# A change to a kernel

A Trainium2 kernel in Tile for eight cores. Each change is traced through the code before it is run; then its result is given, and at the end why.

## The inputs

From the reference program:

~~~python
kernel_name = 'mk_seq_postln_d1_jaxref_r8_13f5da'
~~~

The reference program's inputs, by name, type and shape, before any split over the cores:

~~~text
L0_attn_hidden_states: bfloat16 [2, 512, 512]
L0_attn_w_in: bfloat16 [1284, 512]
L0_attn_conv_w: bfloat16 [768, 4]
L0_attn_conv_b: bfloat16 [768]
L0_attn_A_log: bfloat16 [4]
L0_attn_D: bfloat16 [4]
L0_attn_dt_bias: bfloat16 [4]
L0_attn_w_out: bfloat16 [512, 512]
L0_attn_ln1_w: bfloat16 [512]
L0_attn_ln2_w: bfloat16 [512]
L0_attn_gate_w: bfloat16 [1792, 512]
L0_attn_up_w: bfloat16 [1792, 512]
L0_attn_down_w: bfloat16 [512, 1792]
L0_ffn_w_gate: bfloat16 [8, 170, 64]
L0_ffn_w_up: bfloat16 [8, 170, 64]
L0_ffn_w_down: bfloat16 [8, 64, 170]
~~~

## The kernel

This version passes the check below. Parts that the changes do not touch are left out, as marked.

~~~python
from contextlib import ExitStack
import numpy as np
import concourse.bass as bass
import concourse.tile as tile
from concourse import mybir
from concourse.libnrt import ArmIdentity
from concourse.replica_groups import get_dma_mask_from_physical
F32 = mybir.dt.float32
BF16 = mybir.dt.bfloat16
ALU = mybir.AluOpType
ACT = mybir.ActivationFunctionType
EPS = 1e-5
_TRIPLES = [(1, 2, 3), (1, 4, 5), (1, 7, 6), (2, 4, 6), (2, 5, 7), (3, 4, 7), (3, 6, 5)]
def _oct_signs():
    s = np.zeros((8, 8, 8))
    s[0, 0, 0] = 1.0
    for i in range(1, 8):
        s[0, i, i] = 1.0
        s[i, 0, i] = 1.0
        s[i, i, 0] = -1.0
    for a, b, c in _TRIPLES:
        for x, y, z in ((a, b, c), (b, c, a), (c, a, b)):
            s[x, y, z] = 1.0
            s[y, x, z] = -1.0
    return [[int(s[i ^ k, i, k]) for k in range(8)] for i in range(8)]
SIGN = _oct_signs()
ARRIVALS = (2, 4, 6, 1, 3, 5, 7)
SG = ((1, 1), (1, -1), (-1, 1), (-1, -1))
def input_shard_spec():
    return {}
def kernel(tc, ins, outs):
    nc = tc.nc
    P = "L0_attn_"
    ins = {k: v[tuple(slice(None) for _ in v.shape)] for k, v in ins.items()}
    out_d = outs[0][:, :, :].flatten_outer_dims()
    x_d = ins[P + "hidden_states"].flatten_outer_dims()
    w_in = ins[P + "w_in"]
    HV = (slice(0, 256), slice(256, 512))
# ... lines 39 to 45 left out
    ):
        def ps(name, dt=F32):
            return pp.tile([128, 512 if dt == F32 else 1024], dt, name=name, tag="b")
        def mm(out, lhsT, rhs, start, stop, **kw):
            nc.tensor.matmul(out, lhsT=lhsT, rhs=rhs, start=start, stop=stop, **kw)
        def ts(out, in0, s1, op0=ALU.mult, s2=None, op1=None, eng=None):
            kw = {} if op1 is None else {"op1": op1}
            (eng or nc.vector).tensor_scalar(out=out, in0=in0, scalar1=s1, scalar2=s2, op0=op0, **kw)
        def tt(out, in0, in1, op, eng=None):
            (eng or nc.vector).tensor_tensor(out=out, in0=in0, in1=in1, op=op)
        def rsqrt(out, a, b):
            tt(out, a, b, ALU.add, eng=nc.gpsimd)
            tt(out, out, nhalf[:], ALU.pow, eng=nc.gpsimd)
        def stt(out, in0, scalar, in1, op0, op1, **kw):
            nc.vector.scalar_tensor_tensor(out=out, in0=in0, scalar=scalar, in1=in1, op0=op0, op1=op1, **kw)
        def act(out, in_, func, **kw):
            nc.scalar.activation(out=out, in_=in_, func=func, **kw)
        ctx.enter_context(tc.manual_schedule(engines={
            mybir.EngineType.PE, mybir.EngineType.Activation, mybir.EngineType.DVE, mybir.EngineType.Pool,
            mybir.EngineType.SP}))
        LNEXP = "natural_log_exp_and_others"
        nc.scalar.preload_act_table_set(LNEXP)
        psp = nc.sync.partition_id()
        pa = nc.scalar.partition_id()
        xs = [ap.tile([128, 512], BF16, name=f"x{s}") for s in range(4)]
        for s, eng, pid in ((3, nc.sync, psp), (1, nc.scalar, pa), (2, nc.sync, psp), (0, nc.scalar, pa)):
            chunk = (pid + (s + 5)) % 8
            eng.dma_start(out=xs[s][:], in_=x_d[bass.ds(chunk * 128, 128), :])
        ones = wp.tile([128, 128], BF16, name="ones")
        nc.vector.memset(ones[:], 1.0)
        par = {n: wp.tile([128, w], BF16, name="par" + n) for n, w in (("c", 512), ("1", 128), ("d", 512), ("2", 128))}
        for t in par.values():
            nc.vector.memset(t[:], 0.0)
        heat = wp.tile([128, 512], BF16, name="heat")
        nc.vector.memset(heat[:], 0.0)
        def warm(n, cols=512):
            heatp = ps("heatp")
            for _ in range(n):
                mm(heatp[:, 0:cols], ones[:], heat[:, 0:cols], True, True)
        ident = wp.tile([128, 128], BF16, name="ident")
        nc.gpsimd.affine_select(out=ident[:], in_=ones[:], pattern=[[-1, 128]], compare_op=ALU.is_equal,
                                fill=0.0, base=0, channel_multiplier=1)
        cw = wp.tile([128, 6, 4], BF16, name="cw")
        cb = wp.tile([128, 768], BF16, name="cb")
        half1 = wp.tile([128, 128], BF16, name="half1")
        hp = wp.tile([128, 3, 4], BF16, name="hp")
        nc.vector.memset(half1[:], 0.5)
        nc.vector.memset(cb[:], 0.0)
        later = wp.tile([128, 128], BF16, name="later")
        tri = wp.tile([128, 128], BF16, name="tri")
        nc.gpsimd.affine_select(out=later[:], in_=ones[:], pattern=[[-1, 128]], compare_op=ALU.is_gt,
                                fill=0.0, base=0, channel_multiplier=1)
        nc.gpsimd.affine_select(out=tri[:], in_=ones[:], pattern=[[1, 128]], compare_op=ALU.is_ge,
                                fill=0.0, base=0, channel_multiplier=-1)
        nc.gpsimd.dma_start(out=par["c"][0:6, :], in_=ins[P + "conv_w"].rearrange("(g p) j -> g (p j)", p=128))
        nc.gpsimd.dma_start(out=par["1"][0:4, :], in_=ins[P + "ln1_w"].rearrange("(k p) -> k p", p=128))
        nc.gpsimd.dma_start(out=par["d"][0:4, :], in_=w_in[1280:1284, :])
        nc.gpsimd.dma_start(out=hp[:, 0, :], in_=ins[P + "dt_bias"].unsqueeze(0).to_broadcast([128, 4]))
        nc.gpsimd.dma_start(out=hp[:, 1, :], in_=ins[P + "A_log"].unsqueeze(0).to_broadcast([128, 4]))
        nc.gpsimd.dma_start(out=cb[0:1, :], in_=ins[P + "conv_b"].unsqueeze(0))
        diag = wp.tile([128, 24, 128], BF16, name="diag")
        cwf = cw[:].rearrange("p g j -> p (g j)")
        def diags(lo, hi):
            nc.gpsimd.affine_select(
                out=diag[:, lo:hi, :], in_=cwf[:, lo:hi].unsqueeze(2).to_broadcast([128, hi - lo, 128]),
                pattern=[[0, hi - lo], [-1, 128]], compare_op=ALU.is_equal, fill=0.0, base=0, channel_multiplier=1)
        wbx = wp.tile([128, 4, 256], BF16, name="wbx")
        wdt = wp.tile([128, 4, 4], BF16, name="wdt")
        wc = wp.tile([128, 4, 512], BF16, name="wc")
        wz = wp.tile([128, 4, 512], BF16, name="wz")
        wo = wp.tile([128, 4, 512], BF16, name="wo")
        nc.sync.dma_start_transpose(out=wbx[:], in_=w_in[512:768, :])
        nc.sync.dma_start_transpose(out=wc[:], in_=w_in[768:1280, :])
        nc.sync.dma_start_transpose(out=wz[:], in_=w_in[0:512, :])
        nc.sync.dma_start_transpose(out=wo[:], in_=ins[P + "w_out"][:, :])
        GR = [(0, 4), (4, 3), (7, 4), (11, 3)]
        wg = [wp.tile([128, 4, 896], BF16, name=f"wg{i}") for i in range(2)]
        wu = [wp.tile([128, 4, 896], BF16, name=f"wu{i}") for i in range(2)]
        wd = [wp.tile([128, 7, 512], BF16, name=f"wd{i}") for i in range(2)]
        for i in range(2):
            nc.sync.dma_start_transpose(out=wg[i][:], in_=ins[P + "gate_w"][i * 896:(i + 1) * 896, :])
            nc.sync.dma_start_transpose(out=wu[i][:], in_=ins[P + "up_w"][i * 896:(i + 1) * 896, :])
        for i in range(2):
            nc.sync.dma_start_transpose(out=wd[i][:], in_=ins[P + "down_w"][:, i * 896:(i + 1) * 896])
        og = wp.tile([85, 8, 128], BF16, name="og")
        ou = wp.tile([85, 8, 128], BF16, name="ou")
        oh = [wp.tile([85, 2, 512], BF16, name=f"oh{c}") for c in range(2)]
        def split_rows(c):
            nc.gpsimd.tensor_copy(out=oh[c][:].rearrange("p h (j d) -> p j h d", d=64),
                                  in_=(og, ou)[c][:].rearrange("p j (h d) -> p j h d", h=2))
        od = wp.tile([128, 4, 170], BF16, name="od")
        def load_up(t, n, lo, eng):
            eng.dma_start(out=t[:, lo:lo + 4, :], in_=ins[n].rearrange("j (p h) d -> p j (h d)", h=2)[:, lo:lo + 4, :])
        def load_down(lo, eng):
            eng.dma_start(out=od[:, lo:lo + 2, :],
                                in_=ins["L0_ffn_w_down"].rearrange("(a j) o d -> (j o) a d", j=2)[:, lo:lo + 2, :])
        pv = nc.vector.partition_id()
        steps = wp.tile([128, 7], F32, name="steps")
        nc.vector.memset(steps[:, 0:3], 0.0)
        nc.vector.memset(steps[:, 3:7], 1.0)
        mask = wp.tile([128, 4], F32, name="mask")
        nc.vector.tensor_copy(out=mask[:], in_=steps[:, bass.ds(pv % 4, 4)])
        eps1 = wp.tile([128, 1], F32, name="eps1")
        nc.vector.memset(eps1[:], EPS)
        every = ap.tile([128, 8, 512], BF16, name="every")
        sums = ap.tile([128, 3], F32, name="sums")
        nc.vector.memset(sums[:], 0.0)
        onesf = wp.tile([128, 128], F32, name="onesf")
        nc.vector.memset(onesf[:], 1.0)
        sgn = wp.tile([128, 2], F32, name="sgn")
# ... lines 156 to 159 left out
        xpre = ap.tile([128, 515], BF16, name="xpre")
        bpre = ap.tile([128, 515], BF16, name="bpre")
        cpre = ap.tile([128, 4, 131], BF16, name="cpre")
        nc.vector.memset(xpre[:, 0:3], 0.0)
        nc.vector.memset(bpre[:, 0:3], 0.0)
        Am = ap.tile([128, 8, 128], BF16, name="Am")
        Ar = ap.tile([128, 4, 128], BF16, name="Ar")
        odp = wp.tile([128, 4, 256], BF16, name="odp")
        nc.vector.memset(Ar[:], 0.0)
        nc.vector.memset(odp[:], 0.0)
        ss = ap.tile([128, 4], F32, name="ss")
        r1 = ap.tile([128, 4], F32, name="r1")
        junk = ap.tile([128, 512], F32, name="junk")
        junkv = ap.tile([128, 512], BF16, name="junkv")
        dg = wp.tile([128, 4, 128], BF16, name="dg")
        xtp = [ps("xt_ps") for k in range(5)]
        warm(8)
        def square(s, eng):
            if eng is nc.scalar:
                act(junk[:], xs[s][:], ACT.Square, accum_out=ss[:, s:s + 1])
            else:
                stt(junkv[:], xs[s][:], 1.0, xs[s][:], ALU.mult, ALU.mult, accum_out=ss[:, s:s + 1])
        ln1f = wp.tile([128, 4], F32, name="ln1f")
        xT = ap.tile([128, 4, 512], BF16, name="xT")
        def rscale(lo, hi):
            act(r1[:, lo:hi], ss[:, lo:hi], ACT.Ln, scale=1.0 / 512, bias=eps1[:])
            act(r1[:, lo:hi], r1[:, lo:hi], ACT.Exp, scale=-0.5)
        def diag_r(s):
            ts(dg[:, s, :], ident[:], r1[:, s:s + 1], ALU.mult, mask[:, s:s + 1], ALU.mult)
        def scaled_t(s):
            for k in range(4):
                mm(xtp[4 if s == 0 and k > 1 else s][:, k * 128:(k + 1) * 128], xs[s][:, k * 128:(k + 1) * 128], dg[:, s, :], True, True)
        def evac(s, eng, ks=(0, 1, 2, 3)):
            o = slice(s * 128, s * 128 + 128)
            if eng is nc.vector:
                n = len(ks)
                tt(xT[:, ks[0]:ks[0] + n, o], xtp[s][:, ks[0] * 128:(ks[0] + n) * 128].rearrange("p (k t) -> p k t", t=128),
                   ln1f[:, ks[0]:ks[0] + n].unsqueeze(2).to_broadcast([128, n, 128]), ALU.mult)
            else:
                for k in ks:
                    act(xT[:, k, o], xtp[s or 4][:, k * 128:(k + 1) * 128], ACT.Copy, scale=ln1f[:, k:k + 1])
        square(3, nc.scalar)
        square(1, nc.vector)
        rscale(3, 4)
        square(2, nc.scalar)
        diag_r(3)
        scaled_t(3)
        wdp = ps("wdp")
        for k in range(4):
            mm(wdp[:, k * 4:k * 4 + 4], par["d"][:, k * 128:(k + 1) * 128], ident[:, 0:4], True, True)
        mm(wdp[:, 16:20], par["1"][:], ident[:, 0:4], True, True)
        cr = par["c"][:].rearrange("g (p j) -> g j p", j=4)
        for j in range(4):
            mm(wdp[:, 24 + j * 6:30 + j * 6], cr[:, j, :], ident[:, 0:6], True, True)
        warm(3)
        square(0, nc.vector)
        rscale(1, 3)
        nc.scalar.copy(out=ln1f[:], in_=wdp[:, 16:20])
        nc.scalar.mul(out=cw[:].rearrange("p g j -> p j g"), in_=wdp[:, 24:48].rearrange("p (j g) -> p j g", j=4), mul=0.5)
        nc.scalar.copy(out=wdt[:].rearrange("p k h -> p (k h)"), in_=wdp[:, 0:16])
        nc.gpsimd.dma_start(out=hp[:, 2, :], in_=ins[P + "D"].unsqueeze(0).to_broadcast([128, 4]))
        nc.gpsimd.dma_start(out=par["2"][0:4, :], in_=ins[P + "ln2_w"].rearrange("(k p) -> k p", p=128))
        load_up(og, "L0_ffn_w_gate", 0, nc.gpsimd)
        diags(0, 8)
        diags(8, 24)
        load_up(ou, "L0_ffn_w_up", 0, nc.gpsimd)
        rscale(0, 1)
        for s in (2, 1, 0):
            diag_r(s)
            scaled_t(s)
        evac(3, nc.scalar)
        evac(2, nc.vector)
        evac(1, nc.vector)
        evac(0, nc.vector, (0, 1))
        evac(0, nc.scalar, (2, 3))
        load_up(og, "L0_ffn_w_gate", 4, nc.scalar)
        negA = wp.tile([128, 4], F32, name="negA")
        act(negA[:], hp[:, 1, :], ACT.Exp)
        dtp = ps("dtp")
        xp, bp = ps("xp"), ps("bp")
        for s in (3, 2, 1, 0):
            rows = slice(s * 128, (s + 1) * 128)
            for k in range(4):
                mm(dtp[:, s * 4:s * 4 + 4], xT[:, k, rows], wdt[:, k, :], k == 0, k == 3)
            for g, t in ((0, xp), (1, bp)):
                for k in range(4):
                    mm(t[:, rows], wbx[:, k, g * 128:(g + 1) * 128], xT[:, k, rows], k == 0, k == 3)
        v = ap.tile([128, 4, 4], F32, name="v")
        nv = ap.tile([128, 4, 4], F32, name="nv")
        dt = ap.tile([128, 4, 4], F32, name="dt")
        dtm = ap.tile([128, 4, 4], F32, name="dtm")
        a = ap.tile([128, 4, 4], F32, name="a")
        nA = wp.tile([128, 4, 4], F32, name="nA")
        ab = ap.tile([128, 16], BF16, name="ab")
        alo = ap.tile([128, 16], BF16, name="alo")
        af = a[:].rearrange("p s h -> p (s h)")
        stt(nA[:], mask[:].unsqueeze(2).to_broadcast([128, 4, 4]), -1.0, negA[:].unsqueeze(1).to_broadcast([128, 4, 4]),
            ALU.mult, ALU.mult)
        tt(v[:], dtp[:, 0:16].rearrange("p (s h) -> p s h", s=4), hp[:, 0, :].unsqueeze(1).to_broadcast([128, 4, 4]), ALU.add)
        stt(nv[:], v[:], -1.0, v[:], ALU.mult, ALU.min)
        act(nv[:], nv[:], ACT.Exp)
        act(nv[:], nv[:], ACT.Ln, bias=1.0)
        nc.scalar.preload_act_table_set("exp_and_others")
        stt(dt[:], v[:], 0.0, nv[:], ALU.max, ALU.add)
        tt(a[:], dt[:], nA[:], ALU.mult)
        aU = [ap.tile([128, 4, 128], BF16, name=f"aU{i}") for i in range(2)]
        nc.vector.tensor_copy(out=ab[:], in_=af)
        tt(alo[:], af, ab[:], ALU.subtract)
        for i, t in enumerate((ab, alo)):
            nc.gpsimd.affine_select(
                out=aU[i][:], in_=t[:, 12:16].unsqueeze(2).to_broadcast([128, 4, 128]),
                pattern=[[0, 4], [1, 128]], compare_op=ALU.is_ge, fill=0.0, base=0, channel_multiplier=-1)
        dI = wp.tile([128, 4, 128], BF16, name="dI")
        nc.gpsimd.affine_select(
            out=dI[:], in_=hp[:, 2, :].unsqueeze(2).to_broadcast([128, 4, 128]),
            pattern=[[0, 4], [-1, 128]], compare_op=ALU.is_equal, fill=0.0, base=0, channel_multiplier=1)
        load_up(ou, "L0_ffn_w_up", 4, nc.gpsimd)
        nc.vector.tensor_copy(out=xpre[:, 3:515], in_=xp[:])
        nc.scalar.copy(out=bpre[:, 3:515], in_=bp[:])
        tt(dtm[:], dt[:], mask[:].unsqueeze(2).to_broadcast([128, 4, 4]), ALU.mult)
        ln2f = wp.tile([128, 4], F32, name="ln2f")
        mm(dtp[:, 16:20], par["2"][:], ident[:, 0:4], True, True)
        nc.scalar.copy(out=ln2f[:], in_=dtp[:, 16:20])
        cps = [ps("c_ps") for hh in range(2)]
        for hh in range(2):
            for h in range(2):
                for k in range(4):
                    hd_ = hh * 2 + h
                    mm(cps[hh][:, h * 131:(h + 1) * 131], wc[:, k, hd_ * 128:(hd_ + 1) * 128], xT[:, k, 381:512], k == 0, k == 3)
        nc.vector.tensor_copy(out=cpre[:, 0:2, :], in_=cps[0][:, 0:262].rearrange("p (h q) -> p h q", h=2))
        nc.scalar.copy(out=cpre[:, 2:4, :], in_=cps[1][:, 0:262].rearrange("p (h q) -> p h q", h=2))
        sc = ap.tile([128, 3], F32, name="sc")
        tht = ap.tile([128, 6], F32, name="tht")
        sud = ap.tile([128, 1], F32, name="sud")
        isud = ap.tile([128, 1], F32, name="isud")
        raw = {n: wp.tile([128, w], BF16, name="raw" + n) for n, w in (("1", 1360), ("m", 512), ("r", 512))}
        low = {n: wp.tile([128, w], BF16, name="low" + n) for n, w in (("1", 1360), ("m", 512), ("r", 512))}
        nhalf = wp.tile([128, 1], F32, name="nhalf")
        nc.vector.memset(nhalf[:], -0.5)
        W1 = {sg: wp.tile([128, 4, 340], BF16, name=f"W1{n}") for n, sg in enumerate(SG)}
        Wm = {sg: wp.tile([128, 8, 64], BF16, name=f"Wm{n}") for n, sg in enumerate((1, -1))}
        Wr = {sg: wp.tile([128, 8, 64], BF16, name=f"Wr{n}") for n, sg in enumerate(SG)}
        def sum_parts():
            part = ap.tile([128, 3, 3], BF16, name="part")
            rest = ap.tile([128, 3], F32, name="rest")
            nc.vector.tensor_copy(out=part[:, 0, :], in_=sums[:])
            tt(rest[:], sums[:], part[:, 0, :], ALU.subtract)
            nc.vector.tensor_copy(out=part[:, 1, :], in_=rest[:])
            tt(part[:, 2, :], rest[:], part[:, 1, :], ALU.subtract)
            return part
        def scales(part):
            tot = ps("tot")
            for i in range(3):
                mm(tot[:, 0:3], ones[:], part[:, i, :], i == 0, i == 2)
            ts(sc[:], tot[:, 0:3], 1.0 / 87040)
            ts(tht[:, 0:3], sc[:], 0.5)
            ts(tht[:, 3:6], sc[:], -0.5)
            tt(sud[:], sc[:, 1:2], sc[:, 2:3], ALU.mult)
            nc.vector.reciprocal(out=isud[:], in_=sud[:])
        def rows_down():
            wf = od[:].rearrange("p a (q h) -> p a h q", h=2)
            cp = nc.gpsimd.tensor_copy
            cp(out=odp[:, :, 0:85], in_=wf[:, :, 0, :])
            cp(out=odp[:, :, 85:128], in_=wf[:, :, 1, 0:43])
            for o in (128, 192):
                cp(out=odp[:, :, o:o + 42], in_=wf[:, :, 1, 43:85])
        def oct_up(a_):
            o = ps("ot_ps", BF16)
            for c in range(2):
                for half in range(2):
                    n = 2 * c + half
                    nc.tensor.transpose(o[:, n * 86:n * 86 + 85],
                                        oh[c][:, half, a_ * 128:(a_ + 1) * 128], ident[0:85, 0:85])
            return o
        def oct_down(blk):
            t = ps("dt_ps", BF16)
            for a_ in range(4):
                nc.tensor.transpose(t[:, a_ * 128:(a_ + 1) * 128], odp[:, a_, blk * 128:(blk + 1) * 128], ident[:])
            return t
        def ternary(out, n, c, view=None, eng=None):
            v = view or (lambda t: t)
            ts(v(low[n][:]), v(raw[n][:]), tht[:, 3 + c:4 + c], ALU.is_lt, eng=eng)
            ts(v(out), v(raw[n][:]), tht[:, c:c + 1], ALU.is_gt, eng=eng)
        def ev_act(o, i):
            nc.scalar.copy(out=o, in_=i)
        def ev_dve(o, i):
            nc.vector.tensor_copy(out=o, in_=i)
        def flat(t):
            return t[:].rearrange("p j d -> p (j d)")
        xt = ap.tile([128, 4, 128], BF16, name="xt")
        bt = ap.tile([128, 3, 128], BF16, name="bt")
        bT = ap.tile([128, 128], BF16, name="bT")
        cT = ap.tile([128, 512], BF16, name="cT")
        xcp = ps("xc_ps")
        for s in range(4):
            o = xcp[:, s * 128:(s + 1) * 128]
            for j in range(4):
                mm(o, xpre[:, s * 128 + j:s * 128 + j + 128], diag[:, j, :], j == 0, False)
            mm(o, half1[:], cb[:, 0:128], False, True)
        wsp = ps("wsp")
        for i, t in enumerate((ab, alo)):
            mm(wsp[:, 0:12], later[:], t[:, 0:12], i == 0, False)
            mm(wsp[:, 0:8], ones[:], t[:, 4:12], False, False)
            mm(wsp[:, 0:4], ones[:], t[:, 8:12], False, i == 1)
        segp = ps("segp")
        csp = ps("csp")
        aUf = [t[:].rearrange("p h q -> p (h q)") for t in aU]
        mm(segp[:], later[:], aUf[0], True, False)
        mm(segp[:], later[:], aUf[1], False, True)
        mm(csp[:], ones[:], aUf[0], True, False)
        mm(csp[:], ones[:], aUf[1], False, True)
        bcp = ps("bc_ps")
        o = bcp[:, 384:512]
        for j in range(4):
            mm(o, diag[:, 4 + j, :], bpre[:, 384 + j:512 + j], j == 0, False)
        mm(o, cb[:, 128:256], half1[:], False, True)
        for s in range(3):
            o = bcp[:, s * 128:(s + 1) * 128]
            for j in range(4):
                mm(o, bpre[:, s * 128 + j:s * 128 + j + 128], diag[:, 4 + j, :], j == 0, False)
            mm(o, half1[:], cb[:, 128:256], False, True)
        ccp = [ps("cc_ps") for _ in range(2)]
        for h in range(4):
            o = ccp[h // 2][:, (h % 2) * 128:(h % 2) * 128 + 128]
            for j in range(4):
                mm(o, diag[:, 8 + h * 4 + j, :], cpre[:, h, j:j + 128], j == 0, False)
            mm(o, cb[:, 256 + h * 128:384 + h * 128], half1[:], False, True)
        zt = [ps("z_ps") for _ in range(2)]
        def zproj(hs):
            for h in hs:
                for k in range(4):
                    mm(zt[h // 2][:, (h % 2) * 128:(h % 2) * 128 + 128], wz[:, k, h * 128:(h + 1) * 128], xT[:, k, 384:512], k == 0, k == 3)
        wt = ap.tile([128, 12], F32, name="wt")
        L = ap.tile([128, 4, 128], BF16, name="L")
        Lf = L[:].rearrange("p h q -> p (h q)")
        E = ap.tile([128, 512], BF16, name="E")
        th = ap.tile([128, 512], F32, name="th")
        junkb = ap.tile([128, 1024], BF16, name="junkb")
        act(junkb[0:85, :], og[:].rearrange("p j e -> p (j e)"), ACT.Abs, accum_out=sums[0:85, 0:1])
        act(th[:], xcp[:], ACT.Tanh)
        stt(xt[:].rearrange("p s c -> p (s c)"), th[:], 1.0, xcp[:], ALU.add, ALU.mult)
        act(wt[:], wsp[:, 0:12], ACT.Exp)
        tt(wt[:], wt[:], dtm[:].rearrange("p s h -> p (s h)")[:, 0:12], ALU.mult)
        xw = ap.tile([128, 3, 4, 128], BF16, name="xw")
        tt(xw[:, 0], xt[:, 0, :].unsqueeze(1).to_broadcast([128, 4, 128]),
           wt[:, 0:4].unsqueeze(2).to_broadcast([128, 4, 128]), ALU.mult, eng=nc.gpsimd)
        split_rows(0)
        load_down(0, nc.gpsimd)
        act(Lf, segp[:], ACT.Exp)
        act(E[:], csp[:], ACT.Exp)
        nc.scalar.preload_act_table_set("silu_and_others")
        for s in (2, 1):
            for h in range(4):
                ts(xw[:, s, h, :], xt[:, s, :], wt[:, s * 4 + h:s * 4 + h + 1])
        act(bt[:].rearrange("p s c -> p (s c)"), bcp[:, 0:384], ACT.Silu, scale=2.0)
        act(bT[:], bcp[:, 384:512], ACT.Silu, scale=2.0)
        for h in range(4):
            stt(L[:, h, :], L[:, h, :], dt[:, 3, h:h + 1], tri[:], ALU.mult, ALU.mult)
        stp = ps("stp")
        for n, s in enumerate((2, 0, 1)):
            mm(stp[:], bt[:, s, :], xw[:, s, :, :].rearrange("p h c -> p (h c)"), n == 0, n == 2)
        cE = ap.tile([128, 512], BF16, name="cE")
        att = ap.tile([128, 512], BF16, name="att")
        prev = ap.tile([128, 512], BF16, name="prev")
        zs = ap.tile([128, 512], F32, name="zs")
        yz = ap.tile([128, 512], BF16, name="yz")
# ... lines 426 to 433 left out
        nc.scalar.copy(out=prev[:], in_=stp[:])
# ... lines 435 to 450 left out
        for hf in range(2):
# ... lines 452 to 454 left out
        ssa = ap.tile([128, 2], F32, name="ssa")
        r2 = ap.tile([128, 1], F32, name="r2")
        h2 = ap.tile([128, 512], BF16, name="h2")
# ... lines 458 to 464 left out
        h2T = ap.tile([128, 4, 128], BF16, name="h2T")
# ... lines 466 to 468 left out
        for k in range(4):
            nc.tensor.transpose(h2p[k // 2][:, (k % 2) * 128:(k % 2) * 128 + 128], h2[:, k * 128:(k + 1) * 128], ident[:])
        for k in (0, 2, 1, 3):
            o = h2p[k // 2][:, (k % 2) * 128:(k % 2) * 128 + 128]
            if k < 2:
                ts(h2T[:, k, :], o, ln2f[:, k:k + 1])
            else:
                act(h2T[:, k, :], o, ACT.Copy, scale=ln2f[:, k:k + 1])
        for a_ in range(4):
            (ev_dve if a_ % 2 else ev_act)(
                raw["1"][:, a_ * 340:(a_ + 1) * 340].rearrange("p (n c) -> p n c", n=4),
                ots[a_][:, 0:344].rearrange("p (n c) -> p n c", n=4)[:, :, 0:85])
        mp = hps
        def mlp_up(i):
            m0, n = GR[i]
            gt, ut = ps("g_ps"), ps("u_ps")
            for w, t in ((wg, gt), (wu, ut)):
                for m in range(m0, m0 + n):
                    for k in range(4):
                        mm(t[:, (m - m0) * 128:(m - m0 + 1) * 128], w[m // 7][:, k, (m % 7) * 128:(m % 7) * 128 + 128], h2T[:, k, :],
                           k == 0, k == 3)
            return gt, ut
        def mlp_down(groups, hf):
            for i in groups:
                m0, n = GR[i]
                for m in range(n):
                    q = m0 + m
                    mm(mp[hf][:, 0:256], ams[i][:, m * 128:(m + 1) * 128], wd[q // 7][:, q % 7, HV[hf]], False, q == 13,
                       skip_group_check=True)
        def mlp_act(i):
            n = GR[i][1] * 128
            sg = ap.tile([128, 512], F32, name="sg", bufs=2)
            act(sg[:, 0:n], gu_[i][0][:, 0:n], ACT.Silu)
            return sg
        def mlp_mul(i, sg):
            n = GR[i][1] * 128
            am = ap.tile([128, 512], BF16, name="am", bufs=4)
            tt(am[:, 0:n], gu_[i][1][:, 0:n], sg[:, 0:n], ALU.mult)
            return am
        gu_ = [mlp_up(0)]
        for i in range(2):
            mm(hps[i][:, 0:256], ident[:], xs[3][:, HV[i]], False, False, skip_group_check=True)
        act(junkb[:, 0:680], od[:].rearrange("p a d -> p (a d)"), ACT.Abs, accum_out=sums[:, 2:3])
        part = sum_parts()
        rows_down()
# ... lines 514 to 525 left out
        ev_act(raw["m"][:], dm[:, 0:512])
        ternary(flat(Wr[1, 1]), "r", 2, eng=nc.gpsimd)
        tt(flat(Wr[1, 1]), flat(Wr[1, 1]), low["r"][:], ALU.subtract, eng=nc.gpsimd)
        ams = [mlp_mul(0, sg)]
        gu_.append(mlp_up(1))
        sg = mlp_act(1)
        tt(w1[1, 1], w1[1, 1], low["1"][:], ALU.subtract)
        ams.append(mlp_mul(1, sg))
        ts(w1[1, -1], w1[1, 1], sgn[:, 0:1])
        act(w1[-1, 1], w1[1, 1], ACT.Copy, scale=sgn[:, 1:2])
        gu_.append(mlp_up(2))
        sg = mlp_act(2)
        ternary(flat(Wm[1]), "m", 2)
        tt(flat(Wm[1]), flat(Wm[1]), low["m"][:], ALU.subtract)
        ams.append(mlp_mul(2, sg))
        ts(flat(Wm[-1]), flat(Wm[1]), -1.0)
        gu_.append(mlp_up(3))
        sg = mlp_act(3)
        ams.append(mlp_mul(3, sg))
        act(w1[-1, -1], w1[1, 1], ACT.Copy, scale=-1.0)
        mlp_down((0, 1), 0)
        mlp_down((0, 1), 1)
        mlp_down((2, 3), 0)
        mlp_down((2, 3), 1)
        def moments(name, halves):
            st = ap.tile([128, 2, 6], F32, name=name + "st")
            for i in range(2):
                nc.vector.bn_stats(out=st[:, i, :], in_=halves(i))
            mv = ap.tile([128, 2], F32, name=name + "mv")
            nc.vector.bn_aggr(out=mv[:], in_=st[:].rearrange("p i s -> p (i s)"))
            return mv
        mv1 = moments("l1", lambda i: mp[i][:, 0:256])
        rs1 = ap.tile([128, 1], F32, name="rs1")
        scg = ap.tile([128, 1], F32, name="scg")
        unit = ap.tile([128, 1], F32, name="unit")
        unit2 = ap.tile([128, 1], F32, name="unit2")
        lnu = ap.tile([128, 1], F32, name="lnu")
        x2b = ap.tile([128, 512], BF16, name="x2b")
        x2s = ap.tile([128, 512], BF16, name="x2s")
        xq = ap.tile([128, 512], BF16, name="xq")
        x2T = [ap.tile([128, 512], BF16, name=f"x2T{i}") for i in range(2)]
        warm(4)
        def transpose_x2(src, dst):
            for i in range(2):
                t = ps("x2_ps", BF16)
                for m in (2 * i, 2 * i + 1):
                    nc.tensor.transpose(t[:, (m % 2) * 128:(m % 2) * 128 + 128], src[:, m * 128:(m + 1) * 128], ident[:])
                if i:
                    act(dst[:, HV[i]], t[:, 0:256], ACT.Copy, scale=-1.0)
                else:
                    ev_dve(dst[:, HV[i]], t[:, 0:256])
# ... lines 577 to 590 left out
        amT = ap.tile([128, 8, 128], BF16, name="amT")
        arT = ap.tile([128, 4, 128], BF16, name="arT")
        fp = [ps("fp") for _ in range(2)]
        started = [False, False]
        def gate_up(k, between=None):
# ... lines 596 to 603 left out
            sg = ap.tile([128, 170], F32, name="osg", bufs=2)
# ... lines 605 to 608 left out
            tt(Ar[:, k // 2, (k % 2) * 64:(k % 2) * 64 + 42], t[:, 298:340], sg[:, 128:170], ALU.mult)
        def trans(src, dst, evac):
            t = ps("at_ps", BF16)
            nc.tensor.transpose(t[:, 0:128], src, ident[:])
            evac(dst, t[:, 0:128])
        def down(lhs, w, last=False, hfs=(0, 1)):
            for hf in hfs:
                for k in range(4 * hf, 4 * hf + 4):
                    mm(fp[hf][:, (k % 4) * 64:(k % 4) * 64 + 64], lhs, w(k), not started[hf], last and k % 4 == 3,
                       skip_group_check=True)
                    started[hf] = True
        def residual():
            for hf in range(2):
                mm(fp[hf][:, 0:256], ident[:], xq[:, HV[hf]], False, False, skip_group_check=True)
        def down_main(i, hfs=(0, 1)):
            down(amT[:, i, :], lambda k: Wm[SIGN[i][k]][:, i ^ k, :], hfs=hfs)
        def down_rem(m, last=False, hfs=(0, 1)):
            down(arT[:, m, :], lambda k: Wr[SIGN[2 * m][k], SIGN[2 * m + 1][k]][:, (2 * m) ^ k, :], last, hfs)
        def tmain(k, evac=None):
            trans(Am[:, k, :], amT[:, k, :], evac or (ev_dve if k % 2 else ev_act))
        def trem(m, evac=ev_dve):
            trans(Ar[:, m, :], arT[:, m, :], evac)
        gate_up(0)
# ... lines 632 to 666 left out
        for hf in range(2):
            down_main(7, hfs=(hf,))
            down_rem(3, last=True, hfs=(hf,))
        mine = ap.tile([128, 512], BF16, name="mine")
        mv2 = moments("l2", lambda i: fp[i][:, 0:256])
        rs2 = ap.tile([128, 1], F32, name="rs2")
        cen = ap.tile([128, 512], F32, name="cen")
        act(rs2[:], mv2[:, 1:2], ACT.Ln, scale=unit2[:], bias=eps1[:])
        act(rs2[:], rs2[:], ACT.Exp, scale=-0.5, bias=lnu[:])
        for hf in range(2):
# ... lines 677 to 697 left out
~~~

## The check

Each version is built for the chip and then run in the instruction-level simulator with its race detector on. The run must end, and the outputs must be finite and agree with the reference within bounds. A version can fail by a data race, a semaphore race, a deadlock, NaN or inf, wrong values, a read of memory that it has not written, or a refusal by the build. The simulator fills memory that was never written with NaN and refuses most reads of bytes that still belong to an earlier tile. Tile gives a tile its slot at its first write; tiles of one tag take their slots in the order in which the code first writes them, while other ready work may be reordered; a deadlock over slots is found when the kernel is built.

## Change 1, to the kernel above

~~~diff
--- before.py
+++ after.py
@@ -65,17 +65,19 @@
             mybir.EngineType.SP}))
         LNEXP = "natural_log_exp_and_others"
         nc.scalar.preload_act_table_set(LNEXP)
-        psp = nc.sync.partition_id()
+        wbx = wp.tile([128, 4, 256], BF16, name="wbx")
+        nc.sync.dma_start_transpose(out=wbx[:], in_=w_in[512:768, :])
         pa = nc.scalar.partition_id()
+        pg = nc.gpsimd.partition_id()
         xs = [ap.tile([128, 512], BF16, name=f"x{s}") for s in range(4)]
-        for s, eng, pid in ((3, nc.sync, psp), (1, nc.scalar, pa), (2, nc.sync, psp), (0, nc.scalar, pa)):
+        for s, eng, pid in ((3, nc.scalar, pa), (2, nc.gpsimd, pg), (1, nc.scalar, pa), (0, nc.gpsimd, pg)):
             chunk = (pid + (s + 5)) % 8
             eng.dma_start(out=xs[s][:], in_=x_d[bass.ds(chunk * 128, 128), :])
         ones = wp.tile([128, 128], BF16, name="ones")
         nc.vector.memset(ones[:], 1.0)
         par = {n: wp.tile([128, w], BF16, name="par" + n) for n, w in (("c", 512), ("1", 128), ("d", 512), ("2", 128))}
-        for t in par.values():
-            nc.vector.memset(t[:], 0.0)
+        for n in ("1", "d", "c", "2"):
+            nc.vector.memset(par[n][:], 0.0)
         heat = wp.tile([128, 512], BF16, name="heat")
         nc.vector.memset(heat[:], 0.0)
         def warm(n, cols=512):
@@ -98,8 +100,8 @@
         nc.gpsimd.affine_select(out=tri[:], in_=ones[:], pattern=[[1, 128]], compare_op=ALU.is_ge,
                                 fill=0.0, base=0, channel_multiplier=-1)
         nc.gpsimd.dma_start(out=par["c"][0:6, :], in_=ins[P + "conv_w"].rearrange("(g p) j -> g (p j)", p=128))
-        nc.gpsimd.dma_start(out=par["1"][0:4, :], in_=ins[P + "ln1_w"].rearrange("(k p) -> k p", p=128))
-        nc.gpsimd.dma_start(out=par["d"][0:4, :], in_=w_in[1280:1284, :])
+        nc.scalar.dma_start(out=par["1"][0:4, :], in_=ins[P + "ln1_w"].rearrange("(k p) -> k p", p=128))
+        nc.scalar.dma_start(out=par["d"][0:4, :], in_=w_in[1280:1284, :])
         nc.gpsimd.dma_start(out=hp[:, 0, :], in_=ins[P + "dt_bias"].unsqueeze(0).to_broadcast([128, 4]))
         nc.gpsimd.dma_start(out=hp[:, 1, :], in_=ins[P + "A_log"].unsqueeze(0).to_broadcast([128, 4]))
         nc.gpsimd.dma_start(out=cb[0:1, :], in_=ins[P + "conv_b"].unsqueeze(0))
@@ -109,24 +111,23 @@
             nc.gpsimd.affine_select(
                 out=diag[:, lo:hi, :], in_=cwf[:, lo:hi].unsqueeze(2).to_broadcast([128, hi - lo, 128]),
                 pattern=[[0, hi - lo], [-1, 128]], compare_op=ALU.is_equal, fill=0.0, base=0, channel_multiplier=1)
-        wbx = wp.tile([128, 4, 256], BF16, name="wbx")
         wdt = wp.tile([128, 4, 4], BF16, name="wdt")
         wc = wp.tile([128, 4, 512], BF16, name="wc")
         wz = wp.tile([128, 4, 512], BF16, name="wz")
         wo = wp.tile([128, 4, 512], BF16, name="wo")
-        nc.sync.dma_start_transpose(out=wbx[:], in_=w_in[512:768, :])
         nc.sync.dma_start_transpose(out=wc[:], in_=w_in[768:1280, :])
         nc.sync.dma_start_transpose(out=wz[:], in_=w_in[0:512, :])
         nc.sync.dma_start_transpose(out=wo[:], in_=ins[P + "w_out"][:, :])
         GR = [(0, 4), (4, 3), (7, 4), (11, 3)]
         wg = [wp.tile([128, 4, 896], BF16, name=f"wg{i}") for i in range(2)]
         wu = [wp.tile([128, 4, 896], BF16, name=f"wu{i}") for i in range(2)]
-        wd = [wp.tile([128, 7, 512], BF16, name=f"wd{i}") for i in range(2)]
+        WD = (10, 4)
+        wd = [wp.tile([128, n, 512], BF16, name=f"wd{i}") for i, n in enumerate(WD)]
         for i in range(2):
             nc.sync.dma_start_transpose(out=wg[i][:], in_=ins[P + "gate_w"][i * 896:(i + 1) * 896, :])
             nc.sync.dma_start_transpose(out=wu[i][:], in_=ins[P + "up_w"][i * 896:(i + 1) * 896, :])
-        for i in range(2):
-            nc.sync.dma_start_transpose(out=wd[i][:], in_=ins[P + "down_w"][:, i * 896:(i + 1) * 896])
+        for i, c0 in enumerate((0, WD[0] * 128)):
+            nc.sync.dma_start_transpose(out=wd[i][:], in_=ins[P + "down_w"][:, c0:c0 + WD[i] * 128])
         og = wp.tile([85, 8, 128], BF16, name="og")
         ou = wp.tile([85, 8, 128], BF16, name="ou")
         oh = [wp.tile([85, 2, 512], BF16, name=f"oh{c}") for c in range(2)]
@@ -172,78 +173,79 @@
         junk = ap.tile([128, 512], F32, name="junk")
         junkv = ap.tile([128, 512], BF16, name="junkv")
         dg = wp.tile([128, 4, 128], BF16, name="dg")
-        xtp = [ps("xt_ps") for k in range(5)]
+        xtp = {s: ps("xt_ps", BF16) for s in (2, 1)}
+        own = [ps("own_ps") for _ in range(2)]
+        xtp[0] = ps("xt_ps", BF16)
         warm(8)
-        def square(s, eng):
-            if eng is nc.scalar:
-                act(junk[:], xs[s][:], ACT.Square, accum_out=ss[:, s:s + 1])
-            else:
-                stt(junkv[:], xs[s][:], 1.0, xs[s][:], ALU.mult, ALU.mult, accum_out=ss[:, s:s + 1])
         ln1f = wp.tile([128, 4], F32, name="ln1f")
         xT = ap.tile([128, 4, 512], BF16, name="xT")
-        def rscale(lo, hi):
-            act(r1[:, lo:hi], ss[:, lo:hi], ACT.Ln, scale=1.0 / 512, bias=eps1[:])
-            act(r1[:, lo:hi], r1[:, lo:hi], ACT.Exp, scale=-0.5)
-        def diag_r(s):
-            ts(dg[:, s, :], ident[:], r1[:, s:s + 1], ALU.mult, mask[:, s:s + 1], ALU.mult)
-        def scaled_t(s):
+        r3 = ap.tile([128, 1], F32, name="r3")
+        nc.vector.memset(r1[:, 3:4], 1.0)
+        def square(s):
+            act(junk[:], xs[s][:], ACT.Square, accum_out=ss[:, s:s + 1])
+        def rscale(out, lo, hi):
+            act(out, ss[:, lo:hi], ACT.Ln, scale=1.0 / 512, bias=eps1[:])
+            act(out, out, ACT.Exp, scale=-0.5)
+        def diag_r(s, r_):
+            ts(dg[:, s, :], ident[:], r_, ALU.mult, mask[:, s:s + 1], ALU.mult)
+        def plain_t(s):
             for k in range(4):
-                mm(xtp[4 if s == 0 and k > 1 else s][:, k * 128:(k + 1) * 128], xs[s][:, k * 128:(k + 1) * 128], dg[:, s, :], True, True)
-        def evac(s, eng, ks=(0, 1, 2, 3)):
-            o = slice(s * 128, s * 128 + 128)
-            if eng is nc.vector:
-                n = len(ks)
-                tt(xT[:, ks[0]:ks[0] + n, o], xtp[s][:, ks[0] * 128:(ks[0] + n) * 128].rearrange("p (k t) -> p k t", t=128),
-                   ln1f[:, ks[0]:ks[0] + n].unsqueeze(2).to_broadcast([128, n, 128]), ALU.mult)
-            else:
-                for k in ks:
-                    act(xT[:, k, o], xtp[s or 4][:, k * 128:(k + 1) * 128], ACT.Copy, scale=ln1f[:, k:k + 1])
-        square(3, nc.scalar)
-        square(1, nc.vector)
-        rscale(3, 4)
-        square(2, nc.scalar)
-        diag_r(3)
-        scaled_t(3)
+                nc.tensor.transpose(xtp[s][:, k * 128:(k + 1) * 128], xs[s][:, k * 128:(k + 1) * 128], ident[:])
+        def evac(s, src, ks):
+            n = len(ks)
+            tt(xT[:, ks[0]:ks[0] + n, s * 128:s * 128 + 128], src.rearrange("p (k t) -> p k t", t=128),
+               ln1f[:, ks[0]:ks[0] + n].unsqueeze(2).to_broadcast([128, n, 128]), ALU.mult)
+        square(3)
+        rscale(r3[:], 3, 4)
+        square(2)
         wdp = ps("wdp")
+        mm(wdp[:, 16:20], par["1"][:], ident[:, 0:4], True, True)
+        nc.vector.tensor_copy(out=ln1f[:], in_=wdp[:, 16:20])
+        plain_t(2)
+        plain_t(1)
+        evac(2, xtp[2][:, 0:512], (0, 1, 2, 3))
         for k in range(4):
             mm(wdp[:, k * 4:k * 4 + 4], par["d"][:, k * 128:(k + 1) * 128], ident[:, 0:4], True, True)
-        mm(wdp[:, 16:20], par["1"][:], ident[:, 0:4], True, True)
-        cr = par["c"][:].rearrange("g (p j) -> g j p", j=4)
-        for j in range(4):
-            mm(wdp[:, 24 + j * 6:30 + j * 6], cr[:, j, :], ident[:, 0:6], True, True)
-        warm(3)
-        square(0, nc.vector)
-        rscale(1, 3)
-        nc.scalar.copy(out=ln1f[:], in_=wdp[:, 16:20])
-        nc.scalar.mul(out=cw[:].rearrange("p g j -> p j g"), in_=wdp[:, 24:48].rearrange("p (j g) -> p j g", j=4), mul=0.5)
-        nc.scalar.copy(out=wdt[:].rearrange("p k h -> p (k h)"), in_=wdp[:, 0:16])
+        plain_t(0)
+        diag_r(3, r3[:])
+        for k in range(4):
+            mm(own[k // 2][:, (k % 2) * 128:(k % 2) * 128 + 128], xs[3][:, k * 128:(k + 1) * 128], dg[:, 3, :], True, True)
+        evac(1, xtp[1][:, 0:512], (0, 1, 2, 3))
+        square(1)
+        for k in (2, 3):
+            act(xT[:, k, 384:512], own[1][:, (k - 2) * 128:(k - 1) * 128], ACT.Copy, scale=ln1f[:, k:k + 1])
+        evac(3, own[0][:, 0:256], (0, 1))
+        evac(0, xtp[0][:, 0:512], (0, 1, 2, 3))
+        nc.vector.tensor_copy(out=wdt[:].rearrange("p k h -> p (k h)"), in_=wdp[:, 0:16])
+        square(0)
+        rscale(r1[:, 0:3], 0, 3)
         nc.gpsimd.dma_start(out=hp[:, 2, :], in_=ins[P + "D"].unsqueeze(0).to_broadcast([128, 4]))
         nc.gpsimd.dma_start(out=par["2"][0:4, :], in_=ins[P + "ln2_w"].rearrange("(k p) -> k p", p=128))
         load_up(og, "L0_ffn_w_gate", 0, nc.gpsimd)
-        diags(0, 8)
-        diags(8, 24)
         load_up(ou, "L0_ffn_w_up", 0, nc.gpsimd)
-        rscale(0, 1)
-        for s in (2, 1, 0):
-            diag_r(s)
-            scaled_t(s)
-        evac(3, nc.scalar)
-        evac(2, nc.vector)
-        evac(1, nc.vector)
-        evac(0, nc.vector, (0, 1))
-        evac(0, nc.scalar, (2, 3))
         load_up(og, "L0_ffn_w_gate", 4, nc.scalar)
         negA = wp.tile([128, 4], F32, name="negA")
         act(negA[:], hp[:, 1, :], ACT.Exp)
         dtp = ps("dtp")
         xp, bp = ps("xp"), ps("bp")
-        for s in (3, 2, 1, 0):
+        for s in (2, 1, 3, 0):
             rows = slice(s * 128, (s + 1) * 128)
-            for k in range(4):
-                mm(dtp[:, s * 4:s * 4 + 4], xT[:, k, rows], wdt[:, k, :], k == 0, k == 3)
             for g, t in ((0, xp), (1, bp)):
                 for k in range(4):
                     mm(t[:, rows], wbx[:, k, g * 128:(g + 1) * 128], xT[:, k, rows], k == 0, k == 3)
+        cr = par["c"][:].rearrange("g (p j) -> g j p", j=4)
+        for j in range(4):
+            mm(wdp[:, 24 + j * 6:30 + j * 6], cr[:, j, :], ident[:, 0:6], True, True)
+        ts(cw[:].rearrange("p g j -> p j g"), wdp[:, 24:48].rearrange("p (j g) -> p j g", j=4), 0.5)
+        for lo, hi in ((0, 4), (4, 8), (8, 24)):
+            diags(lo, hi)
+        for s in range(4):
+            for k in range(4):
+                mm(dtp[:, s * 4:s * 4 + 4], xT[:, k, s * 128:(s + 1) * 128], wdt[:, k, :], k == 0, k == 3)
+        nc.scalar.copy(out=xpre[:, 387:515], in_=xp[:, 384:512])
+        nc.scalar.copy(out=bpre[:, 387:515], in_=bp[:, 384:512])
+        rbp = ps("rbp")
+        rb = ap.tile([128, 384], BF16, name="rb")
         v = ap.tile([128, 4, 4], F32, name="v")
         nv = ap.tile([128, 4, 4], F32, name="nv")
         dt = ap.tile([128, 4, 4], F32, name="dt")
@@ -255,11 +257,24 @@
         af = a[:].rearrange("p s h -> p (s h)")
         stt(nA[:], mask[:].unsqueeze(2).to_broadcast([128, 4, 4]), -1.0, negA[:].unsqueeze(1).to_broadcast([128, 4, 4]),
             ALU.mult, ALU.mult)
-        tt(v[:], dtp[:, 0:16].rearrange("p (s h) -> p s h", s=4), hp[:, 0, :].unsqueeze(1).to_broadcast([128, 4, 4]), ALU.add)
+        tt(v[:], dtp[:, 0:16].rearrange("p (s h) -> p s h", s=4), r1[:].unsqueeze(2).to_broadcast([128, 4, 4]), ALU.mult)
+        tt(v[:], v[:], hp[:, 0, :].unsqueeze(1).to_broadcast([128, 4, 4]), ALU.add)
         stt(nv[:], v[:], -1.0, v[:], ALU.mult, ALU.min)
+        for s in (0, 1, 2):
+            diag_r(s, r1[:, s:s + 1])
+        cps = [ps("c_ps") for hh in range(2)]
+        for hh in range(2):
+            for h in range(2):
+                for k in range(4):
+                    hd_ = hh * 2 + h
+                    mm(cps[hh][:, h * 131:(h + 1) * 131], wc[:, k, hd_ * 128:(hd_ + 1) * 128], xT[:, k, 381:512], k == 0, k == 3)
+            if hh == 0:
+                mm(rbp[:, 0:384], ones[:], dg[:, 0:3, :].rearrange("p s t -> p (s t)"), True, True)
         act(nv[:], nv[:], ACT.Exp)
         act(nv[:], nv[:], ACT.Ln, bias=1.0)
+        nc.scalar.copy(out=rb[:], in_=rbp[:, 0:384])
         nc.scalar.preload_act_table_set("exp_and_others")
+        tt(xpre[:, 3:387], xp[:, 0:384], rb[:], ALU.mult)
         stt(dt[:], v[:], 0.0, nv[:], ALU.max, ALU.add)
         tt(a[:], dt[:], nA[:], ALU.mult)
         aU = [ap.tile([128, 4, 128], BF16, name=f"aU{i}") for i in range(2)]
@@ -274,20 +289,13 @@
             out=dI[:], in_=hp[:, 2, :].unsqueeze(2).to_broadcast([128, 4, 128]),
             pattern=[[0, 4], [-1, 128]], compare_op=ALU.is_equal, fill=0.0, base=0, channel_multiplier=1)
         load_up(ou, "L0_ffn_w_up", 4, nc.gpsimd)
-        nc.vector.tensor_copy(out=xpre[:, 3:515], in_=xp[:])
-        nc.scalar.copy(out=bpre[:, 3:515], in_=bp[:])
+        tt(bpre[:, 3:387], bp[:, 0:384], rb[:], ALU.mult)
         tt(dtm[:], dt[:], mask[:].unsqueeze(2).to_broadcast([128, 4, 4]), ALU.mult)
         ln2f = wp.tile([128, 4], F32, name="ln2f")
-        mm(dtp[:, 16:20], par["2"][:], ident[:, 0:4], True, True)
-        nc.scalar.copy(out=ln2f[:], in_=dtp[:, 16:20])
-        cps = [ps("c_ps") for hh in range(2)]
-        for hh in range(2):
-            for h in range(2):
-                for k in range(4):
-                    hd_ = hh * 2 + h
-                    mm(cps[hh][:, h * 131:(h + 1) * 131], wc[:, k, hd_ * 128:(hd_ + 1) * 128], xT[:, k, 381:512], k == 0, k == 3)
-        nc.vector.tensor_copy(out=cpre[:, 0:2, :], in_=cps[0][:, 0:262].rearrange("p (h q) -> p h q", h=2))
-        nc.scalar.copy(out=cpre[:, 2:4, :], in_=cps[1][:, 0:262].rearrange("p (h q) -> p h q", h=2))
+        for hh, cp in ((0, nc.vector.tensor_copy), (1, nc.scalar.copy)):
+            c3 = cps[hh][:, 0:262].rearrange("p (h q) -> p h q", h=2)
+            cp(out=cpre[:, 2 * hh:2 * hh + 2, 3:131], in_=c3[:, :, 3:131])
+            tt(cpre[:, 2 * hh:2 * hh + 2, 0:3], c3[:, :, 0:3], rb[:, 381:384].unsqueeze(1).to_broadcast([128, 2, 3]), ALU.mult)
         sc = ap.tile([128, 3], F32, name="sc")
         tht = ap.tile([128, 6], F32, name="tht")
         sud = ap.tile([128, 1], F32, name="sud")
@@ -361,6 +369,7 @@
             mm(wsp[:, 0:12], later[:], t[:, 0:12], i == 0, False)
             mm(wsp[:, 0:8], ones[:], t[:, 4:12], False, False)
             mm(wsp[:, 0:4], ones[:], t[:, 8:12], False, i == 1)
+        mm(wsp[:, 16:20], par["2"][:], ident[:, 0:4], True, True)
         segp = ps("segp")
         csp = ps("csp")
         aUf = [t[:].rearrange("p h q -> p (h q)") for t in aU]
@@ -399,6 +408,7 @@
         act(th[:], xcp[:], ACT.Tanh)
         stt(xt[:].rearrange("p s c -> p (s c)"), th[:], 1.0, xcp[:], ALU.add, ALU.mult)
         act(wt[:], wsp[:, 0:12], ACT.Exp)
+        nc.scalar.copy(out=ln2f[:], in_=wsp[:, 16:20])
         tt(wt[:], wt[:], dtm[:].rearrange("p s h -> p (s h)")[:, 0:12], ALU.mult)
         xw = ap.tile([128, 3, 4, 128], BF16, name="xw")
         tt(xw[:, 0], xt[:, 0, :].unsqueeze(1).to_broadcast([128, 4, 128]),
@@ -488,13 +498,12 @@
                         mm(t[:, (m - m0) * 128:(m - m0 + 1) * 128], w[m // 7][:, k, (m % 7) * 128:(m % 7) * 128 + 128], h2T[:, k, :],
                            k == 0, k == 3)
             return gt, ut
-        def mlp_down(groups, hf):
-            for i in groups:
-                m0, n = GR[i]
-                for m in range(n):
-                    q = m0 + m
-                    mm(mp[hf][:, 0:256], ams[i][:, m * 128:(m + 1) * 128], wd[q // 7][:, q % 7, HV[hf]], False, q == 13,
-                       skip_group_check=True)
+        def mlp_down(blocks, hf):
+            for q in blocks:
+                i = max(g for g in range(4) if GR[g][0] <= q)
+                m = q - GR[i][0]
+                mm(mp[hf][:, 0:256], ams[i][:, m * 128:(m + 1) * 128], wd[q // WD[0]][:, q % WD[0], HV[hf]], False, q == 13,
+                   skip_group_check=True)
         def mlp_act(i):
             n = GR[i][1] * 128
             sg = ap.tile([128, 512], F32, name="sg", bufs=2)
@@ -543,10 +552,9 @@
         sg = mlp_act(3)
         ams.append(mlp_mul(3, sg))
         act(w1[-1, -1], w1[1, 1], ACT.Copy, scale=-1.0)
-        mlp_down((0, 1), 0)
-        mlp_down((0, 1), 1)
-        mlp_down((2, 3), 0)
-        mlp_down((2, 3), 1)
+        for blocks in (range(0, 7), range(7, 10), range(10, 14)):
+            for hf in range(2):
+                mlp_down(blocks, hf)
         def moments(name, halves):
             st = ap.tile([128, 2, 6], F32, name=name + "st")
             for i in range(2):
~~~

### Trace

**Step 1. The diff, hunk by hunk.**
- Loads: `wbx` and its DMA transpose come first on SP. `psp` goes and `pg` comes. `xs[3]`, `xs[1]` load from ACT, `xs[2]`, `xs[0]` from Pool. The `par` memsets are reordered.
- `par["1"]` and `par["d"]` load from ACT.
- `wd` becomes 10 and 4 blocks instead of 7 and 7.
- Front end: `xtp` becomes three BF16 PSUM tiles, plus `own` (two F32) and `r3`. Chunks 0..2 are transposed unscaled, chunk 3 is scaled through `dg`. The `cw`, `wdt`, `ln1f` evacuations move to DVE, and `diags` splits into 4, 4, 16.
- Projection: order 2, 1, 3, 0, `dtp` in its own loop, ACT copies of the last 128 columns, new `rbp` (PSUM) and `rb` (SBUF, 768 bytes).
- `v` gains a product with `r1`. `diag_r` for 0..2 moves down and `cps` moves up. `xpre`, `bpre`, `cpre` are scaled by `rb`.
- The `ln2_w` column moves from `dtp[:, 16:20]` to `wsp[:, 16:20]`.
- `mlp_down` takes block numbers.

**Step 2. Does each load have a writer and an index?** `chunk = (pid + (s + 5)) % 8` is unchanged, and each queue uses its own value: `pa` with `nc.scalar`, `pg` with `nc.gpsimd`. All four `xs` are written. The ACT loads of `par` wait for DVE memsets, which need nothing from ACT. `psp` has no remaining use in the printed lines. Lines 156 to 159, 577 to 590 and 677 to 697 are left out, so a use there cannot be judged.

**Step 3. Do two transposing streams overlap?** Every `dma_start_transpose` is still on `nc.sync`. The Trainium skill's page "DMA: Bandwidth & Descriptors" makes the hazard one between different streams. Moving `wbx` earlier stays on one stream.

**Step 4. The `wd` split.** `c0` is 0, then 1280; widths are 1280 and 512, ending at 1792 = 14 * 128. The tiles hold 10 and 4 blocks. `wd[q // WD[0]][:, q % WD[0], ...]`: q = 0 gives (0, 0), q = 9 gives (0, 9), q = 10 gives (1, 0), q = 13 gives (1, 3). The size total is unchanged.

For `i = max(g ... GR[g][0] <= q)`: q = 3 gives group 0, m = 3; q = 4 gives group 1, m = 0; q = 7 gives group 2, m = 0; q = 13 gives group 3, m = 2. The ranges 0..6, 7..9, 10..13 visit each block once per half, and 13 is last with stop. The two halves use different banks, so interleaving adds no bit clearing.

**Step 5. PSUM slots of tag "b".** First writes in code order are heatp, wdp, xtp[2], xtp[1], xtp[0], own[0], own[1], xp, bp, dtp, cps[0], rbp, cps[1]. The buffer count is left out; 8 banks is the hardware ceiling.

With 8, bp is the ninth and takes heatp's slot, whose users are PE matmuls already issued. dtp needs one more slot, freed by `evac(2, ...)`, which waits only on `plain_t(2)` and `ln1f`. cps[0], rbp and cps[1] take slots of xtp[1], xtp[0] and own, freed by DVE and ACT work that precedes these PE instructions. Then xcp and wsp need slots: wdp is freed by the `cw` evacuation. The later tiles can also take the slots of dtp, rbp, xp, bp and cps after their printed readers. No reader of those waits on xcp.

**Step 6. A cycle between engine queues?**
- PE: wdp 16:20, `plain_t(2)`, `plain_t(1)`, wdp 0:16, `plain_t(0)`, own, projections.
- DVE: `ln1f`, evac 2, `diag_r(3, r3[:])`, evac 1, evac 3, evac 0, wdt, cw.
- ACT: square 3, r3, square 2, square 1, own[1] copies, square 0, `r1`.

`diag_r(3)` waits on ACT's r3, which needs only `xs[3]` and constants. The own matmuls wait on it. PE's wdp 0:16 writes wait for the DVE read of that bank, which needs only the earlier matmul. `cw` on DVE waits for PE's cr matmuls, whose prior PE work needs evacs 0..3, all ahead of cw on DVE. The dtp loop waits for wdt, also ahead.

Next, ACT copies `xp[:, 384:512]` and `bp`, waiting on PE projections. DVE's `nA` needs `negA`, ahead of those copies. DVE's v needs `r1` and dtp. Then `diag_r(0..2)` feeds rbp, after cps[0] on PE. ACT runs nv Exp and Ln, needing DVE's nv, then copies rb. DVE's `xpre` product waits for rb, after all DVE work that rbp needs. The chain is acyclic.

**Step 7. Are the new operands legal?** `plain_t` transposes BF16 `xs` into BF16 PSUM, in 128-element contiguous runs starting at multiples of 256 bytes, so every pair fills one word. `evac` reads one PSUM input and one SBUF input. So do the v, xpre, bpre and cpre products. Pool touches none of the PSUM tiles. The own and rbp tiles are F32; rbp writes 384 of 512 columns.

**Step 8. Is the scaling equal?** The partition of dtp is the token, and `r1[:, s]` is that token's factor. For s = 3, `nc.vector.memset(r1[:, 3:4], 1.0)` avoids applying r3 twice. `rscale(r1[:, 0:3], 0, 3)` leaves that column alone.

Should v be masked? It formerly used a zero activation for an absent chunk, now a finite one; `nA` and `dtm` both contain `mask`, so decay and weight stay zero. `mask[:, 3]` reads steps at 3 + pv % 4, always 1.

`ones` times `dg[:, 0:3, :]` broadcasts r*mask of token t to column t on all partitions. Index check: token 0 goes to xpre column 3, token 383 to 386, token 384 to 387; 3:387 and 387:515 meet. For cpre, `xT[:, k, 381:512]` has three unscaled leading columns, times `rb[:, 381:384]`; columns 3:131 are chunk 3, already scaled. `zproj` reads only 384:512.

**Step 9. Uninitialised reads?** `ss[:, 0:3]` has squares 2, 1, 0 before `r1`. cpre columns 0:3 and 3:131 are both written. Every `wdp` slice has a matmul before its evacuation, and `diags` covers 0..23. `ident` rows beyond the six or four loaded meet zeroed `par`. `Ln` for r1 and nv precedes the `exp_and_others` preload.

**Step 10. Does `wsp[:, 16:20]` harm columns 0:12?** Its start clears bits over the bank, per the Trainium skill's page "PSUM — Partial Sum Buffer", but keeps data. The last accumulation there, `mm(wsp[:, 0:4], ..., i == 1)`, comes before it and nothing accumulates after. Columns 8:12 and 4:8 never carry a stop of their own; on the chip stop has no effect. Whether a check tracks groups per element is not stated in the Trainium skill, leaving a small doubt. `par["2"]` is zeroed and loaded earlier; ln2f is written before h2T.

**Step 11. Bank conflicts.** `xp`, `bp` and `cps[hh]` are each read by ACT and DVE in one bank; cps[1] is read by `nc.scalar.copy` then by tt. The accesses are to tracked tiles of one tensor, and same-bank pairs of two engines get an order. The shared xpre, bpre and cpre destinations are disjoint columns.

**Step 12. Weighing.** No printed line leads to a failure. The riskiest new access is the rb-scaled halo of cpre, closed by `rb[:, 381:384]` matching xT columns 381:384. Residual doubts are a left-out use of `psp` and the group check on wsp. The forecast is that the version passes.

Verdict before the run: it passes the check (chance of passing: 77 in 100).

### Result

The version passed the check.

## Why change 1 passed

A near version read memory that it had not written, or went out of bounds:

~~~text
concourse.bass_interp.WorkerFailure: Worker process crashed during simulation: 1 (exit code 1), 2 (exit code 1), 3 (exit code 1), 4 (exit code 1), 5 (exit code 1), 6 (exit code 1), 7 (exit code 1), 8 (exit code 1)
Worker 1 raised RuntimeError: Attempt to read data for sbuf tensor cw_134 (id: 18) accessed memory that's uninitialized
(The other workers' errors are in this exception's `raised`, and on stderr.)
~~~

From that version to this one:

~~~diff
--- before.py
+++ after.py
@@ -223,6 +223,4 @@
         nc.gpsimd.dma_start(out=par["2"][0:4, :], in_=ins[P + "ln2_w"].rearrange("(k p) -> k p", p=128))
         load_up(og, "L0_ffn_w_gate", 0, nc.gpsimd)
-        diags(0, 8)
-        diags(8, 24)
         load_up(ou, "L0_ffn_w_up", 0, nc.gpsimd)
         load_up(og, "L0_ffn_w_gate", 4, nc.scalar)
@@ -236,11 +234,13 @@
                 for k in range(4):
                     mm(t[:, rows], wbx[:, k, g * 128:(g + 1) * 128], xT[:, k, rows], k == 0, k == 3)
-        for s in range(4):
-            for k in range(4):
-                mm(dtp[:, s * 4:s * 4 + 4], xT[:, k, s * 128:(s + 1) * 128], wdt[:, k, :], k == 0, k == 3)
         cr = par["c"][:].rearrange("g (p j) -> g j p", j=4)
         for j in range(4):
             mm(wdp[:, 24 + j * 6:30 + j * 6], cr[:, j, :], ident[:, 0:6], True, True)
         ts(cw[:].rearrange("p g j -> p j g"), wdp[:, 24:48].rearrange("p (j g) -> p j g", j=4), 0.5)
+        for lo, hi in ((0, 4), (4, 8), (8, 24)):
+            diags(lo, hi)
+        for s in range(4):
+            for k in range(4):
+                mm(dtp[:, s * 4:s * 4 + 4], xT[:, k, s * 128:(s + 1) * 128], wdt[:, k, :], k == 0, k == 3)
         nc.scalar.copy(out=xpre[:, 387:515], in_=xp[:, 384:512])
         nc.scalar.copy(out=bpre[:, 387:515], in_=bp[:, 384:512])
~~~

The easiest place to break was the move of the `cw` evacuation. Before the change, `nc.scalar.mul(out=cw[:]...` stood ahead of `diags(0, 8)`. Change 1 moves the `cr` matmuls and the write of `cw` behind the projections, so every reader of `cw` has to move too. The passing version does this: `ts(cw[:].rearrange("p g j -> p j g"), wdp[:, 24:48]..., 0.5)` is followed by `for lo, hi in ((0, 4), (4, 8), (8, 24)): diags(lo, hi)`.

The near version kept `diags(0, 8)` and `diags(8, 24)` between the loads of `par["2"]`/`og` and `ou`, ahead of that `ts`. `diags` reads `cwf`, a view of `cw`. Dependencies follow the order in which the code issues accesses, so these Pool reads had no earlier write to wait for, and the later DVE write could only be ordered after them. The message names tensor `cw_134` as uninitialized; the reading instruction is not named, but `diags` is the only printed reader. The shift of the dtp loop in the same diff does not touch `cw`.

The rule comes from the code order and the message. The three ranges cover 4 + 4 + 16 = 24 diagonals, as `diag` needs. What stale `cw` bytes would do on a chip is not run.

The trace in hindsight. The forecast was right. Step 9 came closest to deciding it, with step 6 placing `cw` behind the `cr` matmuls. One detail of step 11 is false: it says that `xp`, `bp` and `cps[hh]` are each read by ACT and DVE, but `cps[0]` is read by DVE alone, since its `cp` is `nc.vector.tensor_copy` and its halo product is a `tt` on DVE. The slip does not affect the forecast. Step 9 is thin, however: it says "`diags` covers 0..23" and checks writers of the `wdp` slices, but never states that the `ts` into `cw` comes before the first `diags`, which is the one order the near run shows to matter. Steps 2, 4 and 5 lean on left-out lines: other uses of `psp`, the making of `hps`, and the buffer count of tag "b". The pass settles, for the build and simulator, the open doubts of `psp` and of the group check on `wsp[:, 16:20]`.

To carry over. When a change moves the write of a small tile later, as with `cw` here, find every reader, including views such as `cwf` inside helper functions, and check that each call stands after the write in code order.
